# A change to a kernel

A Trainium2 kernel in raw Bass. Each change is traced through the code before it is run; then its result is given, and at the end why.

## The inputs

The reference program's inputs, by name, type and shape:

~~~text
x: float32 [3125, 128]
src: int32 [53125]
dst: int32 [53125]
edge_attr_64: float32 [53125, 64]
edge_weight1: float32 [53125, 1]
L0_gnn_W1: float32 [128, 128]
L0_gnn_a_src1: float32 [4, 32]
L0_gnn_a_dst1: float32 [4, 32]
L0_gnn_b1: float32 [128]
L0_gnn_W2: float32 [128, 128]
L0_gnn_a_src2: float32 [4, 32]
L0_gnn_a_dst2: float32 [4, 32]
L0_gnn_b2: float32 [128]
L1_gnn_W: float32 [128, 128]
L1_gnn_b: float32 [128]
L2_gnn_Wl: float32 [128, 128]
L2_gnn_bl: float32 [128]
L2_gnn_Wr: float32 [128, 128]
L2_gnn_br: float32 [128]
L2_gnn_We: float32 [64, 128]
L2_gnn_att: float32 [4, 32]
L2_gnn_bias_out: float32 [128]
L2_gnn_gn_weight: float32 [128]
L2_gnn_gn_bias: float32 [128]
L2_gnn_gn_mean_scale: float32 [128]
L3_gnn_Wq: float32 [128, 128]
L3_gnn_bq: float32 [128]
L3_gnn_Wk: float32 [128, 128]
L3_gnn_bk: float32 [128]
L3_gnn_Wv: float32 [128, 128]
L3_gnn_bv: float32 [128]
L3_gnn_Wo: float32 [128, 128]
L3_gnn_bo: float32 [128]
~~~

## The kernel

This version passes the check below. Parts that the changes do not touch are left out, as marked.

~~~python
from contextlib import ExitStack
import concourse.bass as bass
from concourse import mybir
ALU = mybir.AluOpType
ACT = mybir.ActivationFunctionType
AX_X = mybir.AxisListType.X
F32 = mybir.dt.float32
I32 = mybir.dt.int32
BF16 = mybir.dt.bfloat16
P = 128
NODES = 3125
EDGES = 53125
D = 128
ED = 64
NP = 125
NI = NODES // NP
GT = 16
TILES = -(-EDGES // (P * GT)) * GT
GROUPS = TILES // GT
QT = 4
# ... lines 21 to 27 left out
NEG = 0.2
# ... lines 29 to 32 left out
VROW = 256
assert NP * NI == NODES and TILES == ACOL // P * GT and GROUPS % 2 == 0 and NCOL + P <= ACOL
GAT1, GAT2, GCN, GATV2, ATTN = range(5)
SOFTMAX = (GAT1, GAT2, GATV2, ATTN)
LN_OF = {GAT1: 0, GCN: 1, GATV2: 2, ATTN: 3}
HEADS = {GAT1: 4, GAT2: 4, GATV2: 4, ATTN: 8}
TF = {GAT1: 136, GAT2: 136, GCN: 128, GATV2: 256, ATTN: 384}
ZR = 27
WP = 12
ROWF = {GAT1: 132, GAT2: 132, GCN: 128, GATV2: 128, ATTN: 256}
WINF = {GAT1: WP, GAT2: WP, GATV2: 128, ATTN: 128}
VOFF = {GAT1: 0, GAT2: 0, GCN: 0, GATV2: 0, ATTN: 128}
C_ID, C_IOTA, C_SAME, C_HM4, C_HM8, C_HX4, C_HX8, C_HZ, C_SZ4, C_SM4, C_SD, C_SZ8, C_DB, C_END = (
# ... lines 46 to 52 stand in the diff
    def at(self, phase, n):
        return sum(self.totals.get(q, 0) for q in range(phase)) + n
def some(n):
    return not isinstance(n, int) or n > 0
class Group:
    def __init__(self, g, par, half):
        self.g, self.par, self.half = g, par, half
class Path:
    def __init__(self, tiles, nodes, added, softmax_adds, gcn_adds):
        self.tiles, self.nodes, self.added = tiles, nodes, added
# ... lines 63 to 73 left out
def build(nc, x_in, src_idx, dst_tile, dst_first, quarter_first, quarter_last, dst_last, dst_last_prev, dst_flat, edge_attr, edge_attr_t,
          edge_weight, weights, w_edge, vectors, bias_rows, consts, out):
    with ExitStack() as ctx:
        def sb(name, shape, dt=F32):
            return ctx.enter_context(nc.sbuf_tensor(name, shape, dt))
        def sem(name):
            return ctx.enter_context(nc.semaphore(name))
# ... lines 81 to 90 left out
        vring = sb("gathered_rows", [P, 2 * GT, VROW])
        oh_mem = sb("one_hot", [P, 3 * GT // 2 * P])
        ohT = sb("one_hot_t", [P, 2, 4 * P])
        tq_sb = sb("edge_features", [P, 2, 4 * P])
        win = sb("window_rows", [P, 8, D])
        ering = sb("edge_attr_ring", [P, 2, GT * ED])
# ... lines 97 to 102 left out
        ident_b = sb("identity", [P, P], BF16)
        s_sb = sb("scores", [P, P])
# ... lines 105 to 136 left out
        cst = sb("constants", [P, C_END])
        wts = sb("weights", [P, 11, D])
        we = sb("w_edge", [ED, D])
        vec = sb("vectors", [P, 13])
        brow = sb("bias_rows", [P, R_END])
# ... lines 142 to 146 left out
        att_col = sb("att_cols", [P, 2, 4])
# ... lines 148 to 155 left out
        oh = oh_mem[:, 0:GT * P].bitcast(BF16).rearrange("p (a b) -> p a b", b=P)
        oh_wide = oh_mem[:, GT * P:3 * GT // 2 * P].rearrange("p (s e) -> p s e", s=2)
        oh_gcn = oh_mem[:, 0:2 * QT * P].rearrange("p (s e) -> p s e", s=2)
        ohT_b = ohT[:, 0, :].bitcast(BF16).rearrange("p (s e) -> p s e", s=2)
        win_b = win[:, :, :].rearrange("p a b -> p (a b)").bitcast(BF16)[:, 0:2 * GT * WP].rearrange(
# ... lines 161 to 163 left out
        kt_sb = ering[:, :, 4 * P:8 * P]
# ... lines 165 to 170 left out
        def temp(par, n, w=1):
            at = (par * 8 + n) * CH
            return vflat[:, at:at + w * CH]
        ident = cst[:, C_ID:C_ID + P]
        tq_flat = tq_sb[:, :, :].rearrange("p s e -> p (s e)")
        end_pen_r = end_pen[:, :].rearrange("p (g e) -> p g e", e=P)[:, :, ::-1]
        psum = [ctx.enter_context(nc.psum_tensor(f"bank{b}", [P, 512], F32)) for b in range(8)]
        b_oht, b_feat, b_keys, b_small, b_sum0, b_sum1, b_e, b_w = psum
        b_sum = (b_sum0, b_sum1)
        p_score, p_chunk = b_small[:, 0:128], b_small[:, 128:256]
# ... lines 181 to 192 stand in the diff
        setup = sem("dve_setup")
        narrow_known = sem("narrow_known")
        drel_made = sem("dst_relative_made")
        waited = sem("waited_apart")
# ... lines 197 to 210 left out
        deg_turned = signal("degree_transposed", {GCN: 1})
        deg_made = signal("degree", {GCN: 2})
        deg_root = signal("degree_root", {GCN: 1})
        idx_copied = signal("src_index_copied", {q: GROUPS for q in ALL})
# ... lines 215 to 230 stand in the diff
        last_turned = signal("last_max_transposed", per_group(1))
        last_copied = signal("last_max_copied", per_group(1))
        carry_made = signal("carry_made", per_group(1))
        carry_out = signal("carry_shifted_made", per_group(3))
        carry_turned = signal("carry_transposed", per_group(1))
        shift_part = signal("shift_without_next", per_group(1))
        shift_made = signal("shift_made", per_group(1))
        diff_made = signal("diff_made", per_group(2))
# ... lines 239 to 250 left out
        resc_copied = signal("rescale_copied", per_group(2))
# ... lines 252 to 301 left out
        def _(sp):
# ... lines 303 to 315 left out
            sp.dma_start(we[:, :], w_edge[:, :]).then_inc(loaded, 16)
            sp.dma_start(brow[:, :], bias_rows[0:1, :].to_broadcast([P, R_END])).then_inc(loaded, 16)
# ... lines 318 to 327 left out
            def layers(path):
                W, added = path.nodes, path.added
# ... lines 330 to 341 left out
                                sp.dma_start(w, tab[:, s, :, ROWF[q]:TF[q]]).then_inc(tab_stored[s], 16)
                def windows(gr):
                    n = GT // path.tiles
# ... lines 345 to 350 stand in the diff
                    def body(gr, before):
                        starts = windows(gr)
# ... lines 353 to 366 stand in the diff
                                if some(gr.g * 16):
                                    sp.wait_ge(win_in[n].sem, win_in[n].at(q, gr.g * 16))
                                sp.dma_start(slot, wtab[q][bass.ds(starts[n], W), :]).then_inc(win_in[n].sem, 16)
                    each_group(sp, body)
                def load_edge_attr(q):
                    def body(gr, before):
                        if some(gr.g * 4 - 4):
                            sp.wait_ge(agg_mm.sem, agg_mm.at(q, gr.g * 4 - 4))
                        v = edge_attr[:, bass.ds(gr.g * (GT * ED), GT * ED)]
                        sp.dma_start(ering[:, gr.par, :], v).then_inc(ea_in[gr.par].sem, 16)
# ... lines 377 to 382 stand in the diff
                        load_edge_attr(q)
                sp.wait_ge(res_added.sem, res_added.at(ATTN, NB))
                sp.dma_start(out.rearrange("(p i) f -> p i f", i=NI), x[0:NP, :, :]).then_inc(out_stored, 16)
# ... lines 386 to 388 left out
            with sp.If(all_narrow > 0):
                layers(NARROW)
# ... lines 391 to 393 left out
        def _(pool):
            pool.wait_ge(loaded, 16 * LOADS)
            def layers(path):
                W, added = path.nodes, path.added
                for q in ALL:
                    pool.wait_ge(tab_stored[0], tab_count(q, TC - 1, 0))
                    pool.wait_ge(tab_stored[1], tab_count(q, TC - 1, 1))
                    def body(gr, before):
                        for b in range(4):
                            if some(gr.half * 64):
                                pool.wait_ge(rows_in[gr.par][b].sem, rows_in[gr.par][b].at(q, gr.half * 64))
                        if some(gr.g):
                            pool.wait_ge(idx_copied.sem, idx_copied.at(q, gr.g))
                        nc.gpsimd.tensor_copy(idx[:, gr.par, :], idx_all[:, bass.ds(gr.g * GT, GT)]).then_inc(
                            idx_copied.sem, 1)
                        pool.wait_ge(idx_copied.sem, idx_copied.at(q, gr.g + 1))
                        for k in range(GT):
                            if k % QT == 0:
                                used = agg_mm if q == GCN else msg_made
                                if some(gr.g * 4 - 8 + k // QT + 1):
                                    pool.wait_ge(used.sem, used.at(q, gr.g * 4 - 8 + k // QT + 1))
                                    pool.sem_inc(waited, 1)
# ... lines 416 to 427 left out
        def _(pe):
            mm, tr = nc.tensor.matmul, nc.tensor.transpose
# ... lines 430 to 437 left out
            def layers(path):
                W, added = path.nodes, path.added
                def turn_hidden(q):
                    for b in range(NB):
# ... lines 442 to 445 left out
                        for j, i in enumerate(batch(b)):
                            last = tr(bank[:, j * NP:(j + 1) * NP], hn[:, i % 8, :], ident[0:NP, 0:NP])
                        last.then_inc(hn_turned.sem, 1)
                def table(q):
# ... lines 450 to 458 left out
                    for i in range(NI):
                        if some(i - 1):
                            pe.wait_ge(tab_made.sem, tab_made.at(q, i - 1))
                        bank = (b_keys, b_e)[i % 2]
                        mm(bank[0:NP, 0:TF[q]], hT[:, i:NODES:NI], rhs, start=True, stop=True).then_inc(tab_mm.sem, 1)
# ... lines 464 to 488 stand in the diff
                            if some(gr.g * 2):
# ... lines 490 to 535 stand in the diff
                            pe.wait_ge(wm_low.sem, wm_low.at(q, gr.g + 1))
                        pe.wait_ge(oh_widened.sem, oh_widened.at(q, gr.g * 4 + u + 1))
                        if some(sums_free(path, u, gr.g, path.softmax_adds)):
                            pe.wait_ge(added.sem, added.at(q, sums_free(path, u, gr.g, path.softmax_adds)))
                        for j in range(QT):
                            mm(sums_of(path, u, j, ZR)[0], msg[:, u % 2, j, :], oh_wide[:, u % 2, j * P:j * P + W],
                               start=j == 0 or path is WIDE, stop=j == QT - 1 or path is WIDE)
                        for j in range(QT):
                            k = QT * u + j
                            last = mm(sums_of(path, u, j, ZR)[1], wm[:, gr.par, k, :], oh[:, gr.par * GT + k, 0:W],
# ... lines 546 to 552 stand in the diff
                        pe.wait_ge(bwd_made.sem, bwd_made.at(q, gr.g + 1))
                        pe.sem_inc(waited, 1)
                        tr(p_last[:, 0:TH], fwd[0:TH, P - 1:P], ident[0:TH, 0:TH])
                        tr(p_first[:, 0:TH], bwd[0:TH, 0:1], ident[0:TH, 0:TH]).then_inc(last_turned.sem, 1)
                    def turn_carry(gr):
                        pe.wait_ge(carry_out.sem, carry_out.at(q, gr.g * 3 + 3))
                        pe.sem_inc(waited, 1)
                        tr(p_carry[0:TH, :], cshift[:, 0:TH], ident[0:1, 0:1])
                        tr(p_own[0:TH, :], rrow[:, 0:TH], ident[0:1, 0:1])
                        tr(p_next[0:TH, :], rnext[:, 0:TH], ident[0:1, 0:1]).then_inc(carry_turned.sem, 1)
                    def turn_weights(gr):
                        if some(gr.g - 1):
                            pe.wait_ge(wm_rest.sem, wm_rest.at(q, gr.g - 1))
                        if some(gr.g * 4 - 4):
                            pe.wait_ge(msg_made.sem, msg_made.at(q, gr.g * 4 - 4))
                            pe.sem_inc(waited, 1)
                        if q != ATTN:
                            pe.wait_ge(mend_made.sem, mend_made.at(q, gr.g + 1))
                            pe.sem_inc(waited, 1)
                            tr(p_wm[gr.par][:, 64:128], mend[0:TH, :], ident[0:TH, 0:TH])
                        pe.wait_ge(wexp_made.sem, wexp_made.at(q, gr.g + 1))
                        pe.sem_inc(waited, 1)
                        tr(p_wm[gr.par][:, 0:TH], wexp[0:TH, 0:P], ident[0:TH, 0:TH]).then_inc(w_turned.sem, 1)
                        hx = C_HX8 if q == ATTN else C_HX4
                        mm(p_resc, cst[0:TH, hx:hx + P], wexp[0:TH, P:P + 1], start=True, stop=True)
# ... lines 578 to 590 stand in the diff
                                aggregate(before, u)
# ... lines 592 to 597 stand in the diff
                        pe.wait_ge(ea_in[gr.par].sem, ea_in[gr.par].at(q, gr.half * 16 + 16))
                        for u in range(4):
                            pe.wait_ge(rows_in[gr.par][u].sem, rows_in[gr.par][u].at(q, gr.half * 64 + 64))
                            pe.wait_ge(oh_made.sem, oh_made.at(q, gr.g * 8 + 2 * u + 2))
                            if some(sums_free(path, u, gr.g, path.gcn_adds)):
                                pe.wait_ge(added.sem, added.at(q, sums_free(path, u, gr.g, path.gcn_adds)))
                            for j in range(QT):
                                mm(sums_of(path, u, j, ED)[0], vring[:, gr.par * GT + QT * u + j, 0:D],
                                   oh_gcn[:, u % 2, j * P:j * P + W],
                                   start=j == 0 or path is WIDE, stop=j == QT - 1 or path is WIDE)
                            for j in range(QT):
                                k = QT * u + j
                                last = mm(sums_of(path, u, j, ED)[1], ering[:, gr.par, ED * k:ED * (k + 1)],
                                          ohT[:, u % 2, j * P:j * P + W],
                                          start=j == 0 or path is WIDE, stop=j == QT - 1 or path is WIDE)
                            last.then_inc(agg_mm.sem, 1)
# ... lines 614 to 616 left out
                def node_products(q):
                    pe.wait_ge(added.sem, added.at(q, path.softmax_adds * GROUPS))
                    for c in range(NCH):
# ... lines 620 to 623 left out
                        if q == GATV2:
                            mm(mb[0:ED, :], cst[0:ZR, C_SD:C_SD + ED], z, start=True, stop=True).then_inc(fin_deg.sem, 1)
# ... lines 626 to 641 left out
                def turn_residual(q):
# ... lines 643 to 650 left out
                    for b in range(NB):
# ... lines 652 to 654 left out
                        for j, i in enumerate(batch(b)):
                            o = bank[0:NP, j * D:(j + 1) * D]
                            if q == ATTN:
                                last = mm(o, acc[:, i:NODES:NI], wt(W_O), start=True, stop=True)
                            else:
                                last = tr(o, acc[:, i:NODES:NI], ident)
                        last.then_inc(res_turned.sem, 1)
                def degrees(q):
                    for i in range(NI):
                        last = tr(b_w[0:NP, 9 * i:9 * i + 9], zacc[0:9, i:NODES:NI], ident[0:9, 0:9])
# ... lines 665 to 695 left out
        def _(act):
            func = nc.scalar.activation
            act.wait_ge(loaded, 16 * LOADS)
            def layers(path):
                W, added = path.nodes, path.added
                def normalize(q):
# ... lines 702 to 704 left out
                    for i in range(NI):
                        if some(i // TB - 1):
                            act.wait_ge(hn_turned.sem, hn_turned.at(q, i // TB - 1))
                        func(hn[:, i % 8, :], x[0:NP, i, :], ACT.Relu, bias=lnv[0:NP, 3, i:i + 1],
                             scale=lnv[0:NP, 2, i:i + 1]).then_inc(hn_made.sem, 1)
                def table(q):
                    for i in range(NI):
# ... lines 712 to 721 left out
                        if q == GCN:
                            func(o, bank[0:NP, 0:TF[q]], ACT.Copy, scale=norm[0:NP, 1, i:i + 1]).then_inc(tab_made.sem, 1)
                        else:
                            func(o, bank[0:NP, 0:TF[q]], ACT.Copy).then_inc(tab_made.sem, 1)
                def softmax_pass(q):
                    H = HEADS[q]
                    TH = H * GT
                    def widen(gr, t):
                        if some(gr.g * 4 + t - 1):
                            act.wait_ge(agg_mm.sem, agg_mm.at(q, gr.g * 4 + t - 1))
                        func(oh_wide[:, t % 2, :].rearrange("p (j n) -> p j n", j=QT)[:, :, 0:W],
                             oh[:, gr.par * GT + 4 * t:gr.par * GT + 4 * t + 4, 0:W], ACT.Copy).then_inc(
                            oh_widened.sem, 1)
# ... lines 735 to 761 stand in the diff
                        act.wait_ge(diff_made.sem, diff_made.at(q, gr.g * 2 + 2))
                        if some(gr.g):
                            act.wait_ge(resc_mm.sem, resc_mm.at(q, gr.g))
                        func(wexp[0:TH, :], diff[0:TH, :], ACT.Exp).then_inc(wexp_made.sem, 1)
                        if before is not None:
                            widen(before, 3)
# ... lines 768 to 770 left out
                        func(wm[:, gr.par, :, 0:8], p_wm[gr.par].rearrange("p (h k) -> p k h", k=GT),
                             ACT.Copy).then_inc(wm_hi.sem, 1)
# ... lines 773 to 776 left out
                        func(resc[:, gr.par, 0:1], p_resc, ACT.Copy).then_inc(resc_copied.sem, 1)
                        func(resc[0:ZR, gr.par, 1:2], p_rescz, ACT.Identity, bias=cst[0:ZR, C_DB:C_DB + 1]).then_inc(resc_copied.sem, 1)
                        act.wait_ge(wm_rest.sem, wm_rest.at(q, gr.g + 1))
                        func(wm[:, gr.par, :, 9:17], wrest[:, :].rearrange("p (h k) -> p k h", k=GT),
                             ACT.Copy).then_inc(wm_mid.sem, 1)
# ... lines 782 to 846 left out
        def _(dve):
# ... lines 848 to 869 left out
            for n, f in ((0, 1.0), (1, -NEG)):
                v.tensor_scalar(att_rep[:, n, :], cst[:, C_SAME:C_SAME + P], vec[:, V_ATT:V_ATT + 1], f,
                                ALU.mult, ALU.mult)
                last = v.tensor_scalar(att_col[:, n, :], cst[:, C_HM4:C_HM4 + 4], vec[:, V_ATT:V_ATT + 1], f,
# ... lines 874 to 900 left out
            for n, w in ((0, W_1), (1, W_2)):
# ... lines 902 to 904 left out
                last = v.tensor_copy(gat_wrep[:, n, :], b_oht[:, 256 * n + 128:256 * n + 256])
            last.then_inc(prepared, 1)
            def layers(path):
                W, added = path.nodes, path.added
                def statistics(q):
                    for i in range(NI):
                        last = v.bn_stats(stat[0:NP, i, :], x[0:NP, i, :])
                    link(last)
                    for i in range(NI):
                        last = v.bn_aggr(mv[0:NP, i, :], stat[0:NP, i, :])
# ... lines 915 to 938 left out
                def split_windows(q):
                    for c in range(TC):
# ... lines 941 to 945 left out
                        part = [wsplit[:, s, :, 4 * n:4 * n + 4] for n in range(3)]
# ... lines 947 to 958 left out
                def windows(gr):
                    n = GT // path.tiles
                    firsts = qfirst if path is NARROW else dfirst
                    dve.load(regs[0:n], firsts[0:1, bass.ds(gr.g * n, n)])
                    return [dve.snap(r, min_val=0, max_val=NODES) for r in regs[0:n]]
# ... lines 964 to 967 left out
                def softmax_pass(q):
                    H = HEADS[q]
                    TH = H * GT
# ... lines 971 to 973 left out
                    def messages(gr, u):
                        rows = vring[:, gr.par * GT + QT * u:gr.par * GT + QT * (u + 1), off:off + D]
                        w = p_wm[gr.par][:, 0:TH].rearrange("p (h k) -> p k h", k=GT)[:, QT * u:QT * (u + 1), :]
                        if q == ATTN:
                            rows = rows.rearrange("e k (d h) -> e k d h", h=H)
                            w = w.unsqueeze(2).to_broadcast([P, QT, D // H, H])
                            o = msg[:, u % 2, :, :].rearrange("e k (d h) -> e k d h", h=H)
                        else:
                            rows = rows.rearrange("e k (h c) -> e k h c", h=H)
# ... lines 983 to 986 left out
                        dve.wait_ge(rows_in[gr.par][u].sem, rows_in[gr.par][u].at(q, gr.half * 64 + 64))
                        if some(gr.g * 4 + u - 1):
                            dve.wait_ge(agg_mm.sem, agg_mm.at(q, gr.g * 4 + u - 1))
                        v.tensor_tensor(o, rows, w, ALU.mult).then_inc(msg_made.sem, 1)
                    def accumulate(gr, u, starts):
                        A, n = path.softmax_adds, QT // path.tiles
                        if u == 0:
                            dve.wait_ge(resc_copied.sem, resc_copied.at(q, gr.g * 2 + 2))
# ... lines 995 to 997 left out
                            v.tensor_tensor(a0, a0, resc[:, gr.par, 0:1], ALU.mult).then_inc(added.sem, 1)
                            v.tensor_tensor(z0, z0, resc[0:ZR, gr.par, 1:2], ALU.mult).then_inc(added.sem, 1)
                        dve.wait_ge(agg_mm.sem, agg_mm.at(q, gr.g * 4 + u + 1))
                        for j in range(n):
                            i = gr.g * A + 2 + 2 * (n * u + j)
                            sa, sz = sums_of(path, u, j, ZR)
                            aw, zw = acc[:, bass.ds(starts[n * u + j], W)], zacc[:, bass.ds(starts[n * u + j], W)]
                            dve.wait_ge(added.sem, added.at(q, i - 1))
# ... lines 1006 to 1017 stand in the diff
                            dve.wait_ge(rows_in[gr.par][3].sem, rows_in[gr.par][3].at(q, gr.half * 64 + 64))
                            for b in range(3):
                                dve.wait_ge(rows_in[gr.par][b].sem, rows_in[gr.par][b].at(q, gr.half * 64 + 64))
                            v.tensor_tensor(hk(s_tmp[:, 0:TH]), p_score[:, 0:TH].rearrange("p (k h) -> p h k", h=H),
                                            vring[:, gr.par * GT:(gr.par + 1) * GT, D:D + 4].rearrange("p k h -> p h k"),
                                            ALU.add).then_inc(score_sum.sem, 1)
                            dve.wait_ge(score_sum.sem, score_sum.at(q, gr.g + 1))
                            if some(gr.g):
                                dve.wait_ge(chunk_in.sem, chunk_in.at(q, gr.g))
                            v.scalar_tensor_tensor(out=s_sb[:, 0:TH], in0=s_tmp[:, 0:TH], scalar=NEG,
                                                   in1=s_tmp[:, 0:TH], op0=ALU.mult, op1=ALU.max).then_inc(
                                score_out.sem, 1)
                    def carry(gr):
                        pen = bass.ds(gr.g * P, P)
                        dve.wait_ge(chunk_in.sem, chunk_in.at(q, gr.g + 1))
                        if some(gr.g):
                            dve.wait_ge(last_turned.sem, last_turned.at(q, gr.g))
                        v.tensor_tensor_scan(fwd[0:TH, :], start_pen[0:TH, pen], p_chunk[0:TH, :], -BIG,
                                             ALU.add, ALU.max).then_inc(fwd_made.sem, 1)
                        dve.wait_ge(fwd_made.sem, fwd_made.at(q, gr.g + 1))
                        v.tensor_tensor_scan(bwd[0:TH, ::-1], end_pen[0:TH, pen], fwd[0:TH, ::-1], -BIG,
                                             ALU.add, ALU.max).then_inc(bwd_made.sem, 1)
                    def row_pens(gr):
                        if some(gr.g):
                            dve.wait_ge(own_made.sem, own_made.at(q, gr.g))
                        v.tensor_copy(row_pen_h[:, 0:H * (GT + 1)].rearrange("p (h k) -> p h k", h=H),
                                      row_pen[:, bass.ds(gr.g, 1), :].to_broadcast([1, H, GT + 1])).then_inc(
                            pens_made.sem, 1)
                        v.tensor_copy(hk(back_pen_h[:, 0:TH]),
                                      back_pen[:, bass.ds(gr.g, 1), :].to_broadcast([1, H, GT])).then_inc(
                            pens_made.sem, 1)
                    def rows(gr):
                        tiles = bass.ds(gr.g * GT, GT)
# ... lines 1051 to 1073 left out
                        v.tensor_tensor(hk(rnext[:, 0:TH])[:, :, 0:GT - 1], hk(rrow[:, 0:TH])[:, :, 1:GT],
                                        cont_pen[:, bass.ds(gr.g * GT + 1, GT - 1)].unsqueeze(1).to_broadcast(
                                            [1, H, GT - 1]), ALU.add).then_inc(carry_out.sem, 1)
                    def weigh(gr):
                        pen = bass.ds(gr.g * P, P)
                        dve.wait_ge(carry_turned.sem, carry_turned.at(q, gr.g + 1))
                        v.scalar_tensor_tensor(out=shift[0:TH, :], in0=first_pen[0:TH, pen], scalar=p_own[0:TH, :],
                                               in1=bwd[0:TH, :], op0=ALU.add, op1=ALU.max).then_inc(shift_part.sem, 1)
                        dve.wait_ge(shift_part.sem, shift_part.at(q, gr.g + 1))
                        v.scalar_tensor_tensor(out=shift[0:TH, :], in0=last_pen[0:TH, pen], scalar=p_next[0:TH, :],
                                               in1=shift[0:TH, :], op0=ALU.add, op1=ALU.max).then_inc(shift_made.sem, 1)
# ... lines 1085 to 1087 left out
                        v.tensor_tensor(diff[0:TH, 0:P], p_chunk[0:TH, :], shift[0:TH, :], ALU.subtract).then_inc(
# ... lines 1089 to 1091 left out
                        if q != ATTN:
                            if some(gr.g):
                                dve.wait_ge(w_turned.sem, w_turned.at(q, gr.g))
                            v.tensor_tensor(mend[0:TH, :], shift[0:TH, :], is_end[0:TH, pen], ALU.mult).then_inc(
# ... lines 1096 to 1103 left out
                                        ALU.subtract).then_inc(wm_rest.sem, 1)
                    def split_low(gr):
                        dve.wait_ge(wm_mid.sem, wm_mid.at(q, gr.g + 1))
                        mid = wm[:, gr.par, :, 9:17]
# ... lines 1108 to 1123 stand in the diff
                            step(gr)
                            if before is not None:
                                accumulate(before, u, starts)
                        split_low(gr)
                    def tail(gr):
                        starts = windows(gr)
# ... lines 1130 to 1135 left out
                    dve.wait_ge(added.sem, added.at(q, path.softmax_adds * GROUPS))
                def gcn_pass(q):
                    def body(gr, before):
                        starts = windows(gr)
                        n = QT // path.tiles
                        def accumulate(u):
                            dve.wait_ge(agg_mm.sem, agg_mm.at(q, gr.g * 4 + u + 1))
                            for j in range(n):
# ... lines 1144 to 1148 left out
                                v.tensor_tensor(aw, aw, sa, ALU.add).then_inc(added.sem, 1)
                                if some(i):
                                    dve.wait_ge(added.sem, added.at(q, i))
                                v.tensor_tensor(ewn, ewn, se, ALU.add).then_inc(added.sem, 1)
# ... lines 1153 to 1232 left out
                def residual(q):
                    for b in range(NB):
# ... lines 1235 to 1240 left out
                        if q == GCN:
                            for j in range(n):
# ... lines 1243 to 1245 left out
                                last = v.scalar_tensor_tensor(out=x[0:NP, i0 + j, :], in0=temp(0, j)[0:NP, 0:D],
                                                              scalar=0.0, in1=x[0:NP, i0 + j, :], op0=ALU.max,
                                                              op1=ALU.add)
                        elif q == ATTN:
# ... lines 1250 to 1254 left out
                            last = v.tensor_tensor(xs, xs, t, ALU.add)
                        else:
                            last = v.tensor_tensor(xs, xs, got, ALU.add)
# ... lines 1258 to 1316 left out
def kernel(**inputs):
# ... lines 1318 to 1320 left out
    arr = {k: np.ascontiguousarray(a) for k, a in inputs.items()}
# ... lines 1322 to 1328 left out
    cst = np.zeros((P, C_END), np.float32)
# ... lines 1330 to 1341 left out
    cst[0:ZR, C_SZ8:C_SZ8 + P] = z == f[None, :] % 8
    cst[0:ZR, C_DB:C_DB + 1] = z == 8
    w = np.concatenate([
        arr["L0_gnn_W1"], arr["L0_gnn_W1"].T, arr["L0_gnn_W2"], arr["L0_gnn_W2"].T, arr["L1_gnn_W"],
        arr["L2_gnn_Wl"], arr["L2_gnn_Wr"], arr["L3_gnn_Wk"].T, arr["L3_gnn_Wv"].T, arr["L3_gnn_Wq"].T,
        arr["L3_gnn_Wo"].T], axis=1)
    vec = np.stack([arr[n].reshape(-1) for n in (
        "L0_gnn_a_src1", "L0_gnn_a_dst1", "L0_gnn_b1", "L0_gnn_a_src2", "L0_gnn_a_dst2", "L0_gnn_b2",
# ... lines 1350 to 1356 stand in the diff
        "dst_tile": dst.reshape(TILES, P).T,
        "dst_first": dst[::P][None, :],
        "quarter_first": dst[::QT * P][None, :],
# ... lines 1360 to 1363 left out
        "edge_attr": attr.reshape(TILES, P, ED).transpose(1, 0, 2).reshape(P, TILES * ED),
# ... lines 1365 to 1378 left out
~~~

## The check

Each version is built for the chip and then run in the instruction-level simulator with its race detector on. The run must end, and the outputs must be finite and agree with the reference within bounds. A version can fail by a data race, a semaphore race, a deadlock, NaN or inf, wrong values, a read of memory that it has not written, or a refusal by the build. The simulator fills memory that was never written with NaN and refuses most reads of bytes that still belong to an earlier tile.

## Change 1, to the kernel above

~~~diff
--- before.py
+++ after.py
@@ -46,7 +46,10 @@
     0, 128, 256, 384, 388, 396, 524, 652, 679, 807, 935, 1063, 1191, 1192)
 (V_AS1, V_AD1, V_B1, V_AS2, V_AD2, V_B2, V_BL, V_BR, V_ATT, V_BO, V_GW, V_GB, V_GM) = range(13)
 (W_1, W_1T, W_2, W_2T, W_G, W_L, W_R, W_K, W_V, W_Q, W_O) = range(11)
-R_G, R_LR, R_KVQ, R_O, R_END = 0, 128, 384, 768, 896
+STEPS = {GATV2: {"add": (1, 3, 7, 11), "leaky": (2, 5, 9, 13), "times": (4, 8, 12, 15), "sum": (6, 10, 14, 16)},
+         ATTN: {"times": (1, 2, 4, 6), "sum": (3, 5, 7, 8)}}
+NSTEP = {GATV2: 16, ATTN: 8}
+R_G, R_LR, R_KVQ, R_O, R_ATT, R_END = 0, 128, 384, 768, 896, 1024
 class Signal:
     def __init__(self, sem, totals):
         self.sem, self.totals = sem, totals
@@ -181,12 +184,19 @@
         p_last, p_first = b_small[0:1, 256:384], b_small[0:1, 384:512]
         p_carry, p_own, p_next = (b_small[:, n:n + 1] for n in range(3))
         p_resc, p_rescz = b_small[:, 8:9], b_small[0:ZR, 9:10]
-        p_oht = b_oht[:, :].bitcast(BF16)[:, 0:4 * P]
+        p_feat = (b_feat, b_keys)
+        p_oht = [[b[:, :].bitcast(BF16)[:, 0:4 * P] for b in (b_oht, b_keys if q in (GAT1, GAT2) else b_oht)] for q in range(5)]
         p_wm = (b_e[:, 0:128], b_w[:, 0:128])
         ALL = range(5)
         per_group = lambda n, phases=SOFTMAX: {q: n * GROUPS for q in phases}
         def signal(name, totals):
             return Signal(sem(name), totals)
+        def turned(path, q, t):
+            if path is NARROW and q == GATV2:
+                return ohT[:, t, :] if t < 2 else ering[:, t - 2, 0:4 * P]
+            return ohT[:, t % 2, :]
+        def turned_before(path, q, t):
+            return t - 3 if path is NARROW and q == GATV2 else t - 1
         NARROW = Path(QT, 64, signal("accumulated_narrow", {**per_group(10), GCN: 8 * GROUPS}), 10, 8)
         WIDE = Path(1, P, signal("accumulated_wide", {**per_group(34), GCN: 32 * GROUPS}), 34, 32)
         loaded = sem("inputs_loaded")
@@ -215,16 +225,15 @@
         rows_in = [[signal(f"rows_gathered{a}{b}", {q: 64 * GROUPS // 2 for q in ALL}) for b in range(4)]
                    for a in range(2)]
         win_in = [signal(f"window_loaded{k}", per_group(16)) for k in range(GT)]
-        ea_in = [signal(f"edge_attr_loaded{s}", {GCN: 16 * GROUPS // 2, GATV2: 32 * GROUPS}) for s in range(2)]
+        ea_in = [signal(f"edge_attr_loaded{s}", {GCN: 16 * GROUPS // 2 if s < 2 else 0, GATV2: 16 * GROUPS}) for s in range(4)]
         oh_made = signal("one_hot_made", {**per_group(4), GCN: 8 * GROUPS})
         oh_turned = signal("one_hot_transposed", per_group(4))
         oh_copied = signal("one_hot_t_copied", per_group(4))
         feat_mm = signal("edge_features_product", per_group(4))
-        feat_act = signal("edge_features_copied", per_group(4, (GATV2, ATTN)))
-        feat_mul = signal("query_times_key", per_group(4, (ATTN,)))
-        score_mm = signal("score_product", per_group(4, (GATV2, ATTN)))
+        score_step = signal("score_steps", {q: NSTEP[q] * GROUPS for q in NSTEP})
+        we_in = sem("w_edge_in_windows")
         score_sum = signal("score_summed", per_group(1, (GAT1, GAT2)))
-        score_out = signal("scores_copied", per_group(1))
+        score_out = signal("scores_copied", per_group(1, (GAT1, GAT2)))
         chunk_in = signal("scores_transposed", per_group(1))
         fwd_made = signal("running_max_made", per_group(1))
         bwd_made = signal("tile_max_made", per_group(1))
@@ -345,6 +354,8 @@
                     firsts = qfirst if path is NARROW else dfirst
                     sp.load(regs[0:n], firsts[0:1, bass.ds(gr.g * n, n)])
                     return [sp.snap(r, min_val=0, max_val=NODES) for r in regs[0:n]]
+                def load_w_edge():
+                    sp.dma_start(win[W:, :, :], w_edge.unsqueeze(1).to_broadcast([ED, 8, D])).then_inc(we_in, 16)
                 def load_windows(q):
                     sp.wait_ge(tab_stored[0], tab_count(q, TC - 1, 0))
                     sp.wait_ge(tab_stored[1], tab_count(q, TC - 1, 1))
@@ -353,14 +364,17 @@
                         if q in (GAT1, GAT2):
                             if some(gr.g * 4 - 4):
                                 sp.wait_ge(feat_mm.sem, feat_mm.at(q, gr.g * 4 - 4))
+                                sp.sem_inc(waited, 1)
                         for t in range(4):
                             if q in (GATV2, ATTN):
-                                if some(gr.g * 4 + t - 1):
-                                    sp.wait_ge(feat_mm.sem, feat_mm.at(q, gr.g * 4 + t - 1))
+                                if some(gr.g * 4 + turned_before(path, q, t)):
+                                    sp.wait_ge(feat_mm.sem, feat_mm.at(q, gr.g * 4 + turned_before(path, q, t)))
+                                    sp.sem_inc(waited, 1)
                             if q == GATV2:
                                 e0 = gr.g * (GT * P) + t * 4 * P
-                                sp.dma_start(ering[0:ED, t % 2, 0:4 * P],
-                                             edge_attr_t[:, bass.ds(e0, 4 * P)]).then_inc(ea_in[t % 2].sem, 16)
+                                place = turned(path, q, t)[W:, :] if path is NARROW else ering[0:ED, t % 2, 0:4 * P]
+                                sp.dma_start(place, edge_attr_t[:, bass.ds(e0, 4 * P)]).then_inc(
+                                    ea_in[t].sem, 16)
                             for n in range(QT // path.tiles * t, QT // path.tiles * (t + 1)):
                                 slot = (win_b[:W, gr.par * GT + n, :] if q in (GAT1, GAT2) else
                                         win[:W, gr.par * 4 + n if path is NARROW else n % 8, :])
@@ -377,6 +391,8 @@
                     each_group(sp, body)
                 for q in ALL:
                     store_tables(q)
+                    if q == GATV2 and path is NARROW:
+                        load_w_edge()
                     if q in WINF:
                         load_windows(q)
                     else:
@@ -464,25 +480,23 @@
                 def softmax_pass(q):
                     H = HEADS[q]
                     TH = H * GT
+                    banks_t = 2 if q in (GAT1, GAT2) else 1
                     def turn_one_hot(gr, t):
                         pe.wait_ge(oh_made.sem, oh_made.at(q, gr.g * 4 + t + 1))
-                        if some(gr.g * 4 + t):
-                            pe.wait_ge(oh_copied.sem, oh_copied.at(q, gr.g * 4 + t))
+                        if some(gr.g * 4 + t - banks_t + 1):
+                            pe.wait_ge(oh_copied.sem, oh_copied.at(q, gr.g * 4 + t - banks_t + 1))
                         pe.sem_inc(waited, 1)
                         for j in range(4):
-                            last = tr(p_oht[0:W, j * P:(j + 1) * P], oh[:, gr.par * GT + 4 * t + j, 0:W], ident_b[:, :])
+                            last = tr(p_oht[q][t % 2][0:W, j * P:(j + 1) * P], oh[:, gr.par * GT + 4 * t + j, 0:W], ident_b[:, :])
                         last.then_inc(oh_turned.sem, 1)
                     def edge_features(gr, t):
                         pe.wait_ge(oh_copied.sem, oh_copied.at(q, gr.g * 4 + t + 1))
+                        if q == GATV2:
+                            pe.wait_ge(ea_in[t].sem, ea_in[t].at(q, gr.g * 16 + 16))
                         if q in (GATV2, ATTN):
-                            pe.wait_ge(rows_in[gr.par][t].sem, rows_in[gr.par][t].at(q, gr.half * 64 + 64))
-                        if q == GATV2:
-                            pe.wait_ge(ea_in[t % 2].sem, ea_in[t % 2].at(q, gr.g * 32 + 16 * (t // 2) + 16))
-                            if some(gr.g * 4 + t):
-                                pe.wait_ge(feat_act.sem, feat_act.at(q, gr.g * 4 + t))
-                        if q == ATTN:
-                            if some(gr.g * 4 + t):
-                                pe.wait_ge(feat_mul.sem, feat_mul.at(q, gr.g * 4 + t))
+                            read = STEPS[q]["add" if q == GATV2 else "times"][t - 2] - (NSTEP[q] if t < 2 else 0)
+                            if some(gr.g * NSTEP[q] + read):
+                                pe.wait_ge(score_step.sem, score_step.at(q, gr.g * NSTEP[q] + read))
                         if q in (GAT1, GAT2) and t == 0:
                             if some(gr.g):
                                 pe.wait_ge(score_sum.sem, score_sum.at(q, gr.g))
@@ -490,46 +504,25 @@
                                 pe.wait_ge(resc_copied.sem, resc_copied.at(q, gr.g * 2))
                         for j in range(4):
                             k = 4 * t + j
-                            rows = vring[:, gr.par * GT + k, 0:D]
                             n = k // path.tiles
                             if k % path.tiles == 0:
                                 pe.wait_ge(win_in[n].sem, win_in[n].at(q, gr.g * 16 + 16))
-                            w = (win_b[:W, gr.par * GT + n, :] if q in (GAT1, GAT2) else
-                                 win[:W, gr.par * 4 + n if path is NARROW else n % 8, :])
-                            o = ohT[:W, t % 2, j * P:(j + 1) * P]
-                            f = b_feat[:, j * P:(j + 1) * P]
+                            e = slice(j * P, (j + 1) * P)
+                            slot = gr.par * 4 + n if path is NARROW else n % 8
+                            f = p_feat[t % 2][:, e]
                             if q in (GAT1, GAT2):
-                                o = ohT_b[:W, t % 2, j * P:(j + 1) * P]
                                 for part in range(3):
-                                    last = mm(p_score[:, 4 * k:4 * k + 4], o, w[:, 4 * part:4 * part + 4],
+                                    last = mm(p_score[:, 4 * k:4 * k + 4], ohT_b[:W, t % 2, e],
+                                              win_b[:W, gr.par * GT + n, 4 * part:4 * part + 4],
                                               start=part == 0, stop=part == 2)
                             elif q == GATV2:
-                                mm(f, rows, ident, start=True, stop=False)
-                                mm(f, w, o, start=False, stop=False)
-                                last = mm(f, we[:, :], ering[0:ED, t % 2, j * P:(j + 1) * P], start=False, stop=True)
+                                last = mm(f, turned(path, q, t)[:, e], win[:, slot, :], start=True,
+                                          stop=path is NARROW)
+                                if path is WIDE:
+                                    last = mm(f, ering[0:ED, t % 2, e], we[:, :], start=False, stop=True)
                             else:
-                                tr(b_keys[:, j * P:(j + 1) * P], rows, ident)
-                                last = mm(f, w, o, start=True, stop=True)
+                                last = mm(f, turned(path, q, t)[:W, e], win[:W, slot, :], start=True, stop=True)
                         last.then_inc(feat_mm.sem, 1)
-                    def scores(gr, t):
-                        if q == GATV2:
-                            pe.wait_ge(feat_act.sem, feat_act.at(q, gr.g * 4 + t + 1))
-                        else:
-                            pe.wait_ge(feat_mul.sem, feat_mul.at(q, gr.g * 4 + t + 1))
-                        if t == 0:
-                            if some(gr.g):
-                                pe.wait_ge(score_out.sem, score_out.at(q, gr.g))
-                            if some(gr.g * 2):
-                                pe.wait_ge(resc_copied.sem, resc_copied.at(q, gr.g * 2))
-                        for j in range(4):
-                            k = 4 * t + j
-                            o, e = p_score[:, H * k:H * k + H], slice(j * P, (j + 1) * P)
-                            if q == GATV2:
-                                mm(o, tq_sb[:, t % 2, e], att_col[:, 0, :], start=True, stop=False)
-                                last = mm(o, kt_sb[:, t % 2, e], att_col[:, 1, :], start=False, stop=True)
-                            else:
-                                last = mm(o, tq_sb[:, t % 2, e], cst[:, C_HM8:C_HM8 + 8], start=True, stop=True)
-                        last.then_inc(score_mm.sem, 1)
                     def aggregate(gr, u):
                         pe.wait_ge(msg_made.sem, msg_made.at(q, gr.g * 4 + u + 1))
                         if u == 0:
@@ -546,7 +539,10 @@
                                       start=j == 0 or path is WIDE, stop=j == QT - 1 or path is WIDE)
                         last.then_inc(agg_mm.sem, 1)
                     def turn_scores(gr):
-                        pe.wait_ge(score_out.sem, score_out.at(q, gr.g + 1))
+                        if q in (GAT1, GAT2):
+                            pe.wait_ge(score_out.sem, score_out.at(q, gr.g + 1))
+                        else:
+                            pe.wait_ge(score_step.sem, score_step.at(q, (gr.g + 1) * NSTEP[q]))
                         pe.sem_inc(waited, 1)
                         tr(p_chunk[0:TH, :], s_sb[:, 0:TH], ident).then_inc(chunk_in.sem, 1)
                     def turn_ends(gr):
@@ -578,13 +574,11 @@
                         mm(p_rescz, cst[0:TH, C_HZ:C_HZ + ZR], wexp[0:TH, P:P + 1], start=True,
                            stop=True).then_inc(resc_mm.sem, 1)
                     def body(gr, before):
+                        turn_one_hot(gr, 0)
                         for t in range(4):
-                            turn_one_hot(gr, t)
+                            if t < 3:
+                                turn_one_hot(gr, t + 1)
                             edge_features(gr, t)
-                            if t > 0 and q in (GATV2, ATTN):
-                                scores(gr, t - 1)
-                        if q in (GATV2, ATTN):
-                            scores(gr, 3)
                         for u, step in enumerate((turn_scores, turn_ends, turn_carry, turn_weights)):
                             step(gr)
                             if before is not None:
@@ -592,6 +586,8 @@
                     def tail(gr):
                         for u in range(4):
                             aggregate(gr, u)
+                    if q == GATV2 and path is NARROW:
+                        pe.wait_ge(we_in, 16)
                     each_group(pe, body, tail)
                 def gcn_pass(q):
                     def body(gr, before):
@@ -735,27 +731,10 @@
                     def body(gr, before):
                         for t in range(4):
                             act.wait_ge(oh_turned.sem, oh_turned.at(q, gr.g * 4 + t + 1))
-                            if some(gr.g * 4 + t - 1):
-                                act.wait_ge(feat_mm.sem, feat_mm.at(q, gr.g * 4 + t - 1))
-                            func(ohT_b[:W, t % 2, :] if q in (GAT1, GAT2) else ohT[:W, t % 2, :], p_oht[:W, :], ACT.Copy).then_inc(oh_copied.sem, 1)
-                            if q == GATV2:
-                                act.wait_ge(feat_mm.sem, feat_mm.at(q, gr.g * 4 + t + 1))
-                                if some(gr.g * 4 + t - 1):
-                                    act.wait_ge(score_mm.sem, score_mm.at(q, gr.g * 4 + t - 1))
-                                func(tq_sb[:, t % 2, :], b_feat[:, :], ACT.Relu)
-                                func(kt_sb[:, t % 2, :], b_feat[:, :], ACT.Relu, scale=-1.0).then_inc(feat_act.sem, 1)
-                            if q == ATTN:
-                                act.wait_ge(feat_mm.sem, feat_mm.at(q, gr.g * 4 + t + 1))
-                                if some(gr.g * 4 + t - 1):
-                                    act.wait_ge(feat_mul.sem, feat_mul.at(q, gr.g * 4 + t - 1))
-                                func(kt_sb[:, t % 2, :], b_keys[:, :], ACT.Copy).then_inc(feat_act.sem, 1)
-                        if q in (GATV2, ATTN):
-                            act.wait_ge(score_mm.sem, score_mm.at(q, gr.g * 4 + 4))
-                            if some(gr.g):
-                                act.wait_ge(chunk_in.sem, chunk_in.at(q, gr.g))
-                            func(s_sb[:, 0:TH].rearrange("p (h k) -> p h k", k=GT),
-                                 p_score[:, 0:TH].rearrange("p (k h) -> p h k", h=H), ACT.Copy,
-                                 scale=0.25 if q == ATTN else 1.0).then_inc(score_out.sem, 1)
+                            if some(gr.g * 4 + turned_before(path, q, t)):
+                                act.wait_ge(feat_mm.sem, feat_mm.at(q, gr.g * 4 + turned_before(path, q, t)))
+                            func(ohT_b[:W, t % 2, :] if q in (GAT1, GAT2) else turned(path, q, t)[:W, :],
+                                 p_oht[q][t % 2][:W, :], ACT.Copy).then_inc(oh_copied.sem, 1)
                         if before is not None:
                             for t in range(3):
                                 widen(before, t)
@@ -1006,12 +985,40 @@
                             v.tensor_tensor(aw, aw, sa, ALU.add).then_inc(added.sem, 1)
                             dve.wait_ge(added.sem, added.at(q, i))
                             v.tensor_tensor(zw, zw, sz, ALU.add).then_inc(added.sem, 1)
-                    def query_times_key(gr, t):
-                        dve.wait_ge(feat_act.sem, feat_act.at(q, gr.g * 4 + t + 1))
-                        if some(gr.g * 4 + t - 1):
-                            dve.wait_ge(score_mm.sem, score_mm.at(q, gr.g * 4 + t - 1))
-                        v.tensor_tensor(tq_sb[:, t % 2, :], kt_sb[:, t % 2, :], b_feat[:, :], ALU.mult).then_inc(
-                            feat_mul.sem, 1)
+                    def edge_scores(gr, t, step):
+                        base, at = gr.g * NSTEP[q], STEPS[q]
+                        f, act_f = tq_sb[:, t % 2, :], kt_sb[:, t % 2, :]
+                        tiles = lambda ap: ap.rearrange("e (k f) -> e k f", f=D)
+                        keys = vring[:, gr.par * GT + QT * t:gr.par * GT + QT * (t + 1), 0:D]
+                        if step == ("add" if q == GATV2 else "times"):
+                            dve.wait_ge(feat_mm.sem, feat_mm.at(q, gr.g * 4 + t + 1))
+                            dve.wait_ge(rows_in[gr.par][t].sem, rows_in[gr.par][t].at(q, gr.half * 64 + 64))
+                            if t > 1:
+                                dve.wait_ge(score_step.sem, score_step.at(q, base + at["sum"][t - 2]))
+                        if step == "add":
+                            last = v.tensor_tensor(tiles(f), tiles(p_feat[t % 2][:, :]), keys, ALU.add)
+                        elif step == "leaky":
+                            dve.wait_ge(score_step.sem, score_step.at(q, base + at["add"][t]))
+                            last = v.scalar_tensor_tensor(out=act_f, in0=f, scalar=NEG, in1=f, op0=ALU.mult,
+                                                          op1=ALU.max)
+                        elif step == "times" and q == GATV2:
+                            dve.wait_ge(score_step.sem, score_step.at(q, base + at["leaky"][t]))
+                            last = v.tensor_tensor(tiles(f), tiles(act_f), brow[:, R_ATT:R_ATT + D].unsqueeze(
+                                1).to_broadcast([P, QT, D]), ALU.mult)
+                        elif step == "times":
+                            last = v.scalar_tensor_tensor(out=tiles(f), in0=tiles(p_feat[t % 2][:, :]), scalar=0.25,
+                                                          in1=keys, op0=ALU.mult, op1=ALU.mult)
+                        else:
+                            dve.wait_ge(score_step.sem, score_step.at(q, base + at["times"][t]))
+                            if t == 0:
+                                if some(gr.g):
+                                    dve.wait_ge(chunk_in.sem, chunk_in.at(q, gr.g))
+                            parts = (tiles(f).rearrange("e k (h c) -> e k h c", h=H) if q == GATV2 else
+                                     tiles(f).rearrange("e k (d h) -> e k h d", h=H))
+                            last = v.tensor_reduce(
+                                s_sb[:, 0:TH].rearrange("p (h k) -> p k h", k=GT)[:, QT * t:QT * (t + 1), :],
+                                parts, AX_X, ALU.add)
+                        last.then_inc(score_step.sem, 1)
                     def scores(gr):
                         if q in (GAT1, GAT2):
                             dve.wait_ge(feat_mm.sem, feat_mm.at(q, gr.g * 4 + 4))
@@ -1108,16 +1115,29 @@
                         v.tensor_tensor(wm[:, gr.par, :, 18:26], wrest[:, :].rearrange("p (h k) -> p k h", k=GT),
                                         mid, ALU.subtract).then_inc(wm_low.sem, 1)
                     def body(gr, before):
-                        starts = windows(before) if before is not None else None
-                        row_pens(gr)
                         for t in range(4):
                             one_hots(gr, t, oh[:, gr.par * GT + QT * t:gr.par * GT + QT * (t + 1), 0:W]).then_inc(
                                 oh_made.sem, 1)
-                            if q == ATTN and t > 0:
-                                query_times_key(gr, t - 1)
-                        if q == ATTN:
-                            query_times_key(gr, 3)
-                        scores(gr)
+                        row_pens(gr)
+                        starts = windows(before) if before is not None else None
+                        if q in (GAT1, GAT2):
+                            scores(gr)
+                        elif q == GATV2:
+                            for t in range(5):
+                                if t < 4:
+                                    edge_scores(gr, t, "add")
+                                if t > 0:
+                                    edge_scores(gr, t - 1, "times")
+                                if t < 4:
+                                    edge_scores(gr, t, "leaky")
+                                if t > 0:
+                                    edge_scores(gr, t - 1, "sum")
+                        else:
+                            for t in range(5):
+                                if t < 4:
+                                    edge_scores(gr, t, "times")
+                                if t > 0:
+                                    edge_scores(gr, t - 1, "sum")
                         for u, step in enumerate((carry, rows, weigh, split_rest)):
                             if before is not None:
                                 messages(before, u)
@@ -1350,7 +1370,8 @@
         "L2_gnn_bl", "L2_gnn_br", "L2_gnn_att", "L2_gnn_bias_out", "L2_gnn_gn_weight", "L2_gnn_gn_bias",
         "L2_gnn_gn_mean_scale")], axis=1)
     rows = np.concatenate([arr[n] for n in (
-        "L1_gnn_b", "L2_gnn_bl", "L2_gnn_br", "L3_gnn_bk", "L3_gnn_bv", "L3_gnn_bq", "L3_gnn_bo")])[None, :]
+        "L1_gnn_b", "L2_gnn_bl", "L2_gnn_br", "L3_gnn_bk", "L3_gnn_bv", "L3_gnn_bq", "L3_gnn_bo")]
+                          + [arr["L2_gnn_att"].reshape(-1)])[None, :]
     data = {
         "x": arr["x"],
         "src_idx": src.reshape(TILES, P).T,
~~~

### Trace

**1. Inventory.**
- Constants: `STEPS`, `NSTEP`, `R_ATT`; `R_END` grows from 896 to 1024, so `brow` grows by 512 bytes a partition.
- PSUM views: `p_feat = (b_feat, b_keys)`. `p_oht[q]` alternates `b_oht` and `b_keys` for GAT1 and GAT2.
- `turned`: GATV2 NARROW has four places, two in `ohT` and two in `ering[:, :, 0:512]`.
- Semaphores: `ea_in` becomes four; `score_step` and `we_in` are new; `feat_act`, `feat_mul`, `score_mm` go.
- SP: `load_w_edge` fills `win[64:]`, and edge attributes go to partitions 64 to 127.
- PE: one-hot turned one step ahead, products edge-major, `scores` gone, `turn_scores` waits on `score_step`.
- ACT: only the one-hot copy stays in the first stage.
- DVE: `edge_scores`; `one_hots` moved first. Host: attention row appended.

**2. Do the `STEPS` numbers match the issue order?**
GATV2, t=0: add0=1, leaky0=2. t=1: add1=3, times0=4, leaky1=5, sum0=6. t=2: 7, times1=8, leaky2=9, sum1=10. t=3: 11, 12, 13, 14. t=4: times3=15, sum3=16. The table agrees in all four rows.
ATTN: times0=1, times1=2, sum0=3, times2=4, sum1=5, times3=6, sum2=7, sum3=8. It agrees too.

**3. DVE hazards on `tq_sb` and `kt_sb`.**
The Trainium skill says the drain between Vector instructions does not make a same-engine read-after-write safe, so each edge needs a wait. leaky waits add, times waits leaky, sum waits times. Slot reuse at t=2: add2 waits `at["sum"][0]`=6, which also covers times0=4, the reader of `kt_sb` slot 0. At t=3, add3 waits 10, and times1=8.
Can add0 of the next group overtake sum2? In between, `carry` waits `chunk_in`, and PE produced that after `(g+1)*NSTEP`. Ordered.
sum0 overwrites `s_sb` after `chunk_in.at(q, g)`, the last PE read.

**4. Product banks.**
PE at t=2 waits `STEPS["add"][0]`=1, so add0 has left `b_feat`. At t=3 it waits 3. At t=0, index -2 gives 7-16, so for g=1 it waits 7: add2 of group 0. At t=1 it gives 11-16, value 11: add3. For g=0, `some` drops negative values. ATTN: 4-8 and 6-8, times2 and times3. The two engines are never in one bank at once.

**5. One-hot turning, and a possible cycle.**
PE order: turn0, turn1, feat0, turn2, feat1, turn3, feat2, feat3. With one bank, turn3 needs copy2. Copy2 in the two-slot `ohT` needs `feat_mm` 4g+1, that is feat0, already issued. In NARROW GATV2 copy2 needs only 4g-1. DVE issues all four `one_hots` before the scores, so `oh_made` waits on nothing of the score stage. add t waits feat t; feat t+2 waits add t. No cycle.
For GAT, turn t waits 4g+t-1 copies: copy t-2 has emptied the same bank.

**6. First write of `b_keys` as a one-hot bank.**
GAT1, g=0, t=1: `some(0)` is false, so PE waits only `oh_made` 2. Could ACT still be reading table tile i=24, which sits in `b_keys` (24 even)? The DVE increment of `oh_made` follows `split_windows(q)`, which splits the table's four window columns; its wait lines (941 to 945) are left out. Splitting every chunk needs every table row, so that chain should run ACT, DVE, PE. The printed text does not show it, so this stays a small risk. For GATV2 and ATTN, feat1 waits `win_in`, whose load waited on `tab_stored` for the last chunk, which is after `tab_made`. Closed there.

**7. Removed waits on `b_small`.**
Old `scores` waited `resc_copied` before PE wrote the bank. Now the first PE write there in group g is `tr(p_chunk...)`. Can ACT still be reading `p_resc` of g-1? PE has waited `oh_copied` 4g+4; those copies come after both `resc` copies in ACT's stream, and the Trainium skill describes ScalarE as strict FIFO. DVE's reads of `p_chunk` and `p_own` of g-1 precede its `score_step` increments of g. The write is behind both readers.

**8. Edge attributes and windows.**
NARROW: place `turned[64:, :]` is [64, 512], matching 4P edges by ED rows. Reuse at (g, t) waits `feat_mm` 4g+t-3, exactly product (g-1, t): for g=1, t=2 the value is 3. Window slot `par*4+t` was last used in g-2, which is covered. WIDE keeps `t-1`; `ering[0:ED, t % 2]` and slots `n % 8` repeat after two steps, and the count 4g+t-1 covers step t-2.
`ea_in[t]` rises 16 per group and PE waits g*16+16. Offset from GCN: 208 for s<2, 0 for the others, matching who loads. Two loads never share a semaphore in flight, since the later one waits on a product that waited for the earlier one.

**9. Who writes each byte of the joined product?**
lhsT rows 0 to 63 come from the ACT copy (`oh_copied`), rows 64 to 127 from the DMA (`ea_in[t]`). rhs rows 0 to 63 come from `win_in`, rows 64 to 127 from `load_w_edge` (`we_in`, 16, waited by PE before the groups). `win_b[:W]` and the ATTN `win[:W]` leave the upper half alone in NARROW. `kt_sb` uses ering columns 512 to 1023, the turned places 0 to 511. All K=128 rows are defined. The new table stores are behind the earlier GCN readers of `ering` and `ohT`.

**10. Values.**
Product [edge, feature] = onehotᵀ·window + attrᵀ·w_edge, plus source rows from `vring`: the old sum. leaky = max(0.2x, x), equal to relu(x) - 0.2 relu(-x). Times `L2_gnn_att`, summed over c for "(h c)". Row pieces: 128+256+384+128=896, then 128 at `R_ATT`. ATTN carries 0.25 in times and sums d of "(d h)", as in `messages`. Output [P, 4, H] strides agree with the "(h k)" view.

**11. Legality and gathered rows.**
Each new DVE instruction has at most one PSUM input and writes SBUF in fp32; every operand starts at partition 0. Broadcast is only on inputs. PE no longer reads `vring` here; DVE waits `rows_in[par][t]`, and Pool's refill waits `msg_made` of g-2, which follows those reads on DVE. Net semaphores: one more. Growth of 512 bytes is small.

**12. `one_hots` before `row_pens`.**
`row_pens` still waits `own_made` and precedes `rows`. The body of `one_hots` is in left-out lines.

**13. Weighing.**
No certain fault was met. The riskiest new access is the transpose into `b_keys` at GAT, g=0, t=1, resting on `split_windows` before `oh_made`; next comes `p_chunk` without `resc_copied`, closed by `oh_copied`. The forecast is a pass, with a data race as the likeliest alternative.

Verdict before the run: it passes the check (chance of passing: 80 in 100).

### Result

The version passed the check.

## Why change 1 passed

A near version failed with a semaphore race:

~~~text
SemaphoreRace: PE (I-8311) waits for semaphore $150 edge_attr_loaded0 >= 224, which can be met by SP (I-549) (incremented it to 224) and also by SP (I-561) (incremented it to 240): on hardware the wait may pass after either.
~~~

From that version to this one:

~~~diff
--- before.py
+++ after.py
@@ -226,5 +226,5 @@
                    for a in range(2)]
         win_in = [signal(f"window_loaded{k}", per_group(16)) for k in range(GT)]
-        ea_in = [signal(f"edge_attr_loaded{s}", {GCN: 16 * GROUPS // 2, GATV2: 32 * GROUPS}) for s in range(2)]
+        ea_in = [signal(f"edge_attr_loaded{s}", {GCN: 16 * GROUPS // 2 if s < 2 else 0, GATV2: 16 * GROUPS}) for s in range(4)]
         oh_made = signal("one_hot_made", {**per_group(4), GCN: 8 * GROUPS})
         oh_turned = signal("one_hot_transposed", per_group(4))
@@ -365,13 +365,15 @@
                             if some(gr.g * 4 - 4):
                                 sp.wait_ge(feat_mm.sem, feat_mm.at(q, gr.g * 4 - 4))
+                                sp.sem_inc(waited, 1)
                         for t in range(4):
                             if q in (GATV2, ATTN):
                                 if some(gr.g * 4 + turned_before(path, q, t)):
                                     sp.wait_ge(feat_mm.sem, feat_mm.at(q, gr.g * 4 + turned_before(path, q, t)))
+                                    sp.sem_inc(waited, 1)
                             if q == GATV2:
                                 e0 = gr.g * (GT * P) + t * 4 * P
                                 place = turned(path, q, t)[W:, :] if path is NARROW else ering[0:ED, t % 2, 0:4 * P]
                                 sp.dma_start(place, edge_attr_t[:, bass.ds(e0, 4 * P)]).then_inc(
-                                    ea_in[t % 2].sem, 16)
+                                    ea_in[t].sem, 16)
                             for n in range(QT // path.tiles * t, QT // path.tiles * (t + 1)):
                                 slot = (win_b[:W, gr.par * GT + n, :] if q in (GAT1, GAT2) else
@@ -491,5 +493,5 @@
                         pe.wait_ge(oh_copied.sem, oh_copied.at(q, gr.g * 4 + t + 1))
                         if q == GATV2:
-                            pe.wait_ge(ea_in[t % 2].sem, ea_in[t % 2].at(q, gr.g * 32 + 16 * (t // 2) + 16))
+                            pe.wait_ge(ea_in[t].sem, ea_in[t].at(q, gr.g * 16 + 16))
                         if q in (GATV2, ATTN):
                             read = STEPS[q]["add" if q == GATV2 else "times"][t - 2] - (NSTEP[q] if t < 2 else 0)
~~~

The fragile place is GATV2 on the `NARROW` path. `turned_before` returns `t - 3` there, so four edge-attribute loads may be in flight. In group 0 the loads for t=0 and t=2 both go out without a `feat_mm` wait, since 0-3 and 2-3 are negative.

In the near version both increment `ea_in[t % 2]`, that is `ea_in[0]`. GCN leaves 16·26//2 = 208 on it, so t=0 brings 224 and t=2 brings 240. PE's first wait is 208+0+16 = 224, the value in the message; that I-549 is the t=0 load and I-561 the t=2 load is likely.

Here each t has its own `ea_in[t]`, with PE waiting for `gr.g * 16 + 16`. The next load on it first waits for `feat_mm` 4g+t-3, exactly product (g-1, t), and PE issued that product after its own wait on `ea_in[t]`. The original kernel could share two semaphores because its `t - 1` wait held load t until product t-2 had passed its wait.

The message gives the rule. The Trainium skill's DMA page supports it: two DMAs in flight on one semaphore can fill the count before the first has landed. The near version's stale data on a chip is likely, not run.

The trace in hindsight. Step 8 decided it: "the later one waits on a product that waited for the earlier one" is the closing fact, and its numbers recount correctly (208 for s<2, 0 otherwise, 4+2-3 = 3). It did not show that two semaphores would have failed under `t - 3`.

Step 6 rested on left-out lines of `split_windows`, and step 12 on the left-out lines of `one_hots`. The pass settles both doubts for the simulator's check only. On a chip the `b_keys` ordering still depends on those unseen lines.

To carry over. When a change lets more DMA loads run ahead, check for each semaphore on which a wait counts fewer loads than may be in flight that the next load on it waits for something that itself waited for the previous load; if not, give each in-flight slot its own semaphore and recount the waits.
